# A change to a kernel

A Trainium2 kernel in raw Bass. Each change is traced through the code before it is run; then its result is given, and at the end why.

## The inputs

From the reference program:

~~~python
kernel_name = 'mk_adaln_ffn_d2_seqx_r8_380e8b'
~~~

The reference program's inputs, by name, type and shape:

~~~text
x: float32 [128, 32, 512]
cond_128: float32 [128, 128]
fside_S_0: float32 [32]
L0_cond_W0: float32 [128, 128]
L0_cond_b0: float32 [128]
L0_cond_W1: float32 [128, 128]
L0_cond_b1: float32 [128]
L0_cond_W2: float32 [128, 8]
L0_cond_b2: float32 [8]
L0_cond_weight: float32 [8, 32, 32, 1]
L0_cond_bias_k: float32 [8, 32]
L0_ffn_W_base: float32 [512, 512]
L0_ffn_b_base: float32 [512]
L0_ffn_lora_A: float32 [16, 8, 512]
L0_ffn_lora_B: float32 [16, 512, 8]
L0_ffn_router_W: float32 [16, 512]
L0_ffn_router_b: float32 [16]
L0_ffn_domain_prior: float32 [16]
L0_ffn_active: int32 [4]
L1_cond_weight: float32 [32, 8, 9]
L1_cond_c_weight: float32 [32, 128]
L1_ffn_base_W: float32 [512, 512]
L1_ffn_gate_W: float32 [28, 512]
L1_ffn_lora_A: float32 [28, 8, 512]
L1_ffn_lora_B: float32 [28, 512, 8]
~~~

## The kernel

This version passes the check below. Parts that the changes do not touch are left out, as marked.

~~~python
import numpy as np
import concourse.bass as bass
from concourse import mybir
from contextlib import ExitStack
P = 128
BATCH, CH, D = 128, 32, 512
BT = P // CH
NT = BATCH // BT
HC = D // P
NPH, NQ = 4, D // 4
GROUPS, GC, TAPS = 4, 8, 9
CG = BT * GROUPS
WIN = 12
KIM = WIN * GC
KC = KIM + BT
NQP = NQ + 2
E0, ACT0, R = 16, 4, 8
L0N = ACT0 * R
ZS = R + 1
Z0N = ACT0 * ZS
E1 = 28
L1N = E1 * R
H1N = L1N + E1
HB = L1N // 2
K1 = HB
K0 = 3 * L0N + 5
MK = 8
UA = 3
PHASED_OUT = True
SCALING = 2.0
EPS = 1e-12
UNROLL, LAG = 4, 2
C_COND, C_W0, C_W1, C_W2, C_B2, C_B0, C_B1, C_FS, C_CW = 0, 128, 256, 384, 392, 400, 401, 402, 434
C_END = C_CW + CH
class Tile:
    def __init__(self, i, c):
        self.i, self.c = i, c
    def __add__(self, n):
        return Tile(self.i, self.c + n)
    def n(self):
        return self.c if self.i is None else self.i * UNROLL + self.c
    def mod(self, m):
        return self.c % m
    def over(self, m):
        return self.c // m if self.i is None else self.i * (UNROLL // m) + self.c // m
    def count(self, of=1, part=1):
        return self.c * of + part if self.i is None else self.i * (UNROLL * of) + (self.c * of + part)
    def live(self):
        return self.i is not None or 0 <= self.c < NT
def steps(engine, step, first, last, loop_from, loops):
    for c in range(first, loop_from):
        step(Tile(None, c))
    with engine.Fori(0, loops) as i:
        for u in range(UNROLL):
            step(Tile(i, loop_from + u))
    for c in range(loop_from + loops * UNROLL, last + 1):
        step(Tile(None, c))
def build(nc, x, xt, pack, kw, rows_a, rows_b, router, active, b_base, w0, w1, a1, b1, wc, out):
    f32, f32r, i32, u32 = mybir.dt.float32, mybir.dt.float32r, mybir.dt.int32, mybir.dt.uint32
    ALU = mybir.AluOpType
    ACT = mybir.ActivationFunctionType
    X = mybir.AxisListType.X
    ctx = ExitStack()
    with ctx:
        def sb(name, shape, dt=f32):
            return ctx.enter_context(nc.sbuf_tensor(name, shape, dt))
        def pb(name, banks=1):
            return ctx.enter_context(nc.psum_tensor(name, [P, banks * 512], f32))
        def sem(name):
            return ctx.enter_context(nc.semaphore(name))
        scratch = nc.dram_tensor("x1_scratch", (NT, P, NPH, NQP), f32, kind="Internal").ap()
# ... lines 72 to 74 left out
        b1_sb = sb("b1_sb", [K1, 2, D])
        rt_sb = sb("rt_sb", [1, 2, E0])
        act_sb = sb("act_sb", [1, ACT0], i32)
        b0_raw = sb("b0_raw", [K0, D])
        w_sb = sb("w_sb", [P, HC, D])
        a1_sb = sb("a1_sb", [P, HC, H1N])
# ... lines 81 to 85 left out
        a1_hi = sb("a1_hi", [P, HC, H1N], f32r)
        a1_lo = sb("a1_lo", [P, HC, H1N], f32r)
        b0_round = sb("b0_round", [K0, D], f32r)
        b0_stack = sb("b0_stack", [K0, D], f32r)
        b1_hi = sb("b1_hi", [K1, 2, D], f32r)
        b1_lo = sb("b1_lo", [K1, 2, D], f32r)
        mix = sb("mix", [P, NT, P])
        mix_raw = sb("mix_raw", [P, CH // BT * BATCH])
        ident = sb("ident", [P, P])
# ... lines 95 to 139 left out
        win = sb("win", [KC, 2, CG, NQ])
# ... lines 141 to 159 left out
        p_u, p_y0, p_chy, p_t = pb("p_u", 2), pb("p_y0", 2), pb("p_chy", 3), pb("p_t")
        p_cv, p_h1, p_y1 = p_chy[:, 0:512], p_chy[:, 512:1024], p_chy[:, 1024:1536]
        p_mix = p_chy[:, 512:1536]
        p_g1t = p_t[0:K1, 0:2 * P].rearrange("p (a n) -> p a n", a=2)
        p_g0t = p_t[0:K0, 2 * P:3 * P]
        NY = D // 2
        ZA, ZB, ZE = 512 - Z0N - NY, 512, 512 + NY
        HALVES = {"a": (slice(ZA, ZB), slice(0, Z0N + NY)), "b": (slice(ZB, ZE), slice(Z0N + NY, Z0N + D))}
        p_z0 = p_y0[:, ZA:ZA + Z0N]
        p_x1 = p_y0[:, ZA + Z0N:ZE]
        ld_pack, ld_kw, ld_rows_a, ld_rows_b, ld_rt = sem("ld_pack"), sem("ld_kw"), sem("ld_rows_a"), sem("ld_rows_b"), sem("ld_rt")
        ld_act, ld_w1 = sem("ld_act"), sem("ld_w1")
        ld_w0 = [sem(f"ld_w0_{c}") for c in range(HC)]
        ld_a1, ld_b1, ld_wc = sem("ld_a1"), sem("ld_b1"), sem("ld_wc")
# ... lines 174 to 178 left out
        zeroed_id, ident_done, ones_done = sem("zeroed_id"), sem("ident_done"), sem("ones_done")
        iotas_done, mix_zeroed, x1_padded = sem("iotas_done"), sem("mix_zeroed"), sem("x1_padded")
        batch_rows_done, batch_rows_0, lomask_0, lomask_1, lomask_2, lomask_done = sem("batch_rows_done"), sem("batch_rows_0"), sem("lomask_0"), sem("lomask_1"), sem("lomask_2"), sem("lomask_done")
# ... lines 182 to 186 left out
        beta1_moved, wc_beta_done = sem("beta1_moved"), sem("wc_beta_done")
        mix_mm, mix_act_done, mix_dve_done = sem("mix_mm"), sem("mix_act_done"), sem("mix_dve_done")
        raw_act_done, mix_rest_done = sem("raw_act_done"), sem("mix_rest_done")
        iota_e_done, a0_done, a0_hi_done, a0_lo_done = sem("iota_e_done"), sem("a0_done"), sem("a0_hi_done"), sem("a0_lo_done")
        ident_r_done = sem("ident_r_done")
        ones_r_done, w0_hi_dve, rsw0_mm, rsw0_done = sem("ones_r_done"), sem("w0_hi_dve"), sem("rsw0_mm"), sem("rsw0_done")
        w0_hi_act, w0_lo_done = sem("w0_hi_act"), sem("w0_lo_done")
        w1_hi_done, w1_lo_done = sem("w1_hi_done"), sem("w1_lo_done")
        a1_hi_done, a1_lo_done = sem("a1_hi_done"), sem("a1_lo_done")
        b0_round_done, b0_done = sem("b0_round_done"), sem("b0_done")
        b1_hi_done, b1_lo_done = sem("b1_hi_done"), sem("b1_lo_done")
# ... lines 198 to 201 left out
        rsw0b_done = sem("rsw0b_done")
        xt_hi_done, xt_lo_done, mixt_hi_done, mixt_lo_done = sem("xt_hi_done"), sem("xt_lo_done"), sem("mixt_hi_done"), sem("mixt_lo_done")
        u_mm, u_hi_done, u_lo_done = ({h: sem(f"{name}_{h}") for h in "ab"} for name in ("u_mm", "u_hi_done", "u_lo_done"))
        mixed_mm, vact_done, vrow_mm, copied_b = sem("mixed_mm"), sem("vact_done"), sem("vrow_mm"), sem("copied_b")
# ... lines 206 to 220 left out
        def is_last(tile):
            return tile.i is None and tile.c == NT - 1
        def at(tile, c):
            return tile.i is None and tile.c == c
        def y1_bank(tile):
            return p_u[:, 0:512] if is_last(tile) else p_y1
        def after(eng, semaphore, tile, ahead=0, of=1, part=1):
            t = tile + ahead
            if t.live():
                eng.wait_ge(semaphore, t.count(of, part))
        def after_dma(eng, semaphores, tile, ahead=0, count=16):
            t = tile + ahead
            if t.live():
                m = len(semaphores)
                eng.wait_ge(semaphores[t.mod(m)], (t.over(m) + 1) * count)
# ... lines 236 to 239 left out
        def by_phases(a):
            return a[:].rearrange("p (a r o) -> p a r o", r=NPH, o=GC)
        def by_group(a):
            return a.rearrange("p r (a o) -> p a r o", o=GC)
        def mix_blocks(tiles, n, b):
            rows = slice(b * CH, (b + 1) * CH)
            return (mix[rows, tiles, b * CH + n:(b + 1) * CH:BT],
                    p_mix[n * CH:(n + 1) * CH, :].rearrange("p (m t b) -> p t b m", b=BT, t=NT)[:, tiles, b])
        RAW = CH // BT * BATCH // 2
        def raw_blocks(n, b):
            rows = slice(b * CH, (b + 1) * CH)
            return (mix[rows, REST, b * CH + n:(b + 1) * CH:BT],
                    mix_raw[n * CH:(n + 1) * CH, :].rearrange("p (m t b) -> p t b m", b=BT, t=NT)[:, REST, b])
        def by_slot(z):
            return z.rearrange("p (s n) -> p s n", n=ZS)
        FIRST, REST = slice(0, UNROLL), slice(UNROLL, NT)
        W0_ORDER = (0, 2, 1, 3)
        MIX_FIRST, MIX_REST = BT * BT // 2, BT * BT
        @block.sync
        def _(sp):
            def load_w0(c):
                sp.dma_start(w_sb[:, c, :], w0[:, c * D:(c + 1) * D]).then_inc(ld_w0[c], 16)
            def load_xt(t):
                sp.dma_start(xt_sb[:, t % 4, :], xt[t]).then_inc(xt_loaded[t % 4], 16)
# ... lines 264 to 266 left out
            for c in W0_ORDER:
                load_w0(c)
            sp.dma_start(rows_sb[:], rows_a.rearrange("p (c e n) -> p c e n", c=HC, e=E0)).then_inc(ld_rows_a, 16)
            sp.wait_ge(kw_zeroed, 1)
            sp.dma_start(kw_sb[0:MK], kw).then_inc(ld_kw, 16)
# ... lines 272 to 274 left out
            for k in range(ACT0):
                expert = sp.value_load(act_sb[0:1, k:k + 1], min_val=0, max_val=E0 - 1)
                sp.dma_start(b0_raw[k * R:(k + 1) * R], rows_b[bass.ds(expert, 1)].rearrange("e (r d) -> (e r) d", r=R)
                             ).then_inc(ld_rows_b, 16)
            for n in range(2):
                sp.dma_start(b0_raw[3 * L0N + 3 + n:3 * L0N + 4 + n], b_base).then_inc(copied_b, 16)
            sp.dma_start(x_sb[:, 0, :], x_v[0]).then_inc(x_loaded[0], 16)
            sp.wait_ge(w0_lo_done, HC)
            sp.dma_start(w_sb[:], w1.rearrange("p (c d) -> p c d", c=HC)).then_inc(ld_w1, 16)
            sp.dma_start(a1_sb[:], a1.rearrange("p (c n) -> p c n", c=HC)).then_inc(ld_a1, 16)
            load_xt(3)
            sp.wait_ge(ld_rows_b, 16 * ACT0)
            for n in range(1, 3):
                sp.dma_start(b0_raw[n * L0N:(n + 1) * L0N], b0_raw[0:L0N]).then_inc(copied_b, 16)
            sp.wait_ge(beta1_done, 1)
            for b in range(BT):
                sp.dma_start(beta1_rows[KIM + b:KIM + b + 1], beta1[b:BATCH:BT, :]).then_inc(beta1_moved, 16)
            sp.dma_start(x_sb[:, 1, :], x_v[1]).then_inc(x_loaded[1], 16)
            sp.wait_ge(xt_lo_done, 1)
            load_xt(4)
            for n in range(2):
                sp.dma_start(wc_sb[0:KIM, n], wc.rearrange("k (g n) -> k g n", g=GROUPS)).then_inc(ld_wc, 16)
            b1_v = b1.rearrange("p (a d) -> p a d", a=2)
            sp.dma_start(b1_sb[:], b1_v).then_inc(ld_b1, 16)
            def step(s):
                if (s + -1).live():
                    v = s + -1
                    after_dma(sp, x1_stored, v)
                    after(sp, cv_mm, v, -2)
                    for j in range(WIN // NPH):
                        rows = slice(j * NPH * GC, (j + 1) * NPH * GC)
                        sp.dma_start(win[rows, v.mod(2)], windows[v.n()][:, :, j:j + NQ]).then_inc(win_loaded[v.mod(2)], 16)
                if (s + 2).live():
                    after(sp, x1_done, s, -2)
                    sp.dma_start(x_sb[:, (s + 2).mod(4), :], x_v[(s + 2).n()]).then_inc(x_loaded[(s + 2).mod(4)], 16)
                if (s + 5).live():
                    t = s + 5
                    after(sp, xt_lo_done, t, -4)
                    sp.dma_start(xt_sb[:, t.mod(4), :], xt[t.n()]).then_inc(xt_loaded[t.mod(4)], 16)
                if (s + -3).live():
                    v = s + -3
                    after(sp, y_done, v)
                    sp.dma_start(out_v[v.n()], y_sb[:, v.mod(2), :]).then_inc(y_stored[v.mod(2)], 16)
                if s.live():
                    after(sp, x1_done, s)
                    sp.dma_start(scratch[s.n()], x1[:, s.mod(4)]).then_inc(x1_stored[s.mod(4)], 16)
            steps(sp, step, 0, NT + 2, 3, 6)
            for n in range(2):
                sp.wait_ge(y_stored[n], 16 * NT // 2)
        @block.gpsimd
        def _(pool):
            pool.memset(ident[:], 0.0).then_inc(zeroed_id, 1)
            pool.iota(iota_e_i[:], pattern=[[1, E1]], base=0, channel_multiplier=0).then_inc(iotas_done, 1)
            pool.wait_ge(zeroed_id, 1)
            pool.affine_select(out=ident[:], in_=ident[:], compare_op=ALU.not_equal, fill=1.0, base=0,
                               pattern=[[-1, P]], channel_multiplier=1).then_inc(ident_done, 1)
            pool.memset(kw_sb[:], 0.0).then_inc(kw_zeroed, 1)
            pool.memset(att_t[:], 0.0).then_inc(att_t_zeroed, 1)
# ... lines 333 to 343 left out
            def zero_mix(groups):
                for n in groups:
                    pool.memset(mix[:, n * UNROLL:(n + 1) * UNROLL, :], 0.0).then_inc(mix_zeroed, 1)
            zero_mix(range(0, 3))
            pool.wait_ge(ld_act, 16)
# ... lines 349 to 359 left out
            def z_row(t):
                after(pool, z0_done, t, -2)
                pool.tensor_tensor(z_add[:, t.mod(2)], rs0[:], beta0[:, t.n(), :].to_broadcast([P, Z0N]), ALU.mult).then_inc(z_mul_done, 1)
                after(pool, z_mul_done, t)
                logits = z_add[:, t.mod(2)].rearrange("p (s n) -> p s n", n=ZS)[:, :, R]
                pool.tensor_tensor(logits, logits, vrow[:], ALU.add).then_inc(z_add_done, 1)
                after(pool, z_add_done, t)
            pool.wait_ge(beta0_done, 1)
            pool.wait_ge(rs0_done, 1)
            pool.wait_ge(vrow_done, 1)
            z_row(Tile(None, 0))
            def step(s):
                if s.live():
                    if at(s, 0):
                        pool.wait_ge(beta5_done, 1)
                    after(pool, wc_beta_done, s, -1)
                    after(pool, g0_tr, s, -1)
                    pool.tensor_copy(g0s[:, 3 * L0N:K0], beta5[:, s.n(), :]).then_inc(g0_beta_done, 1)
                    after(pool, g0_beta_done, s)
                    if (s + 1).live():
                        z_row(s + 1)
                    if at(s, 1):
                        pool.wait_ge(raw_act_done, 2)
                        pool.wait_ge(mix_zeroed, NT // UNROLL)
                        for n in range(BT):
                            for b in range(BT):
                                pool.tensor_copy(*raw_blocks(n, b)).then_inc(mix_rest_done, 1)
                                pool.wait_ge(mix_rest_done, n * BT + b + 1)
                if s.live():
                    if at(s, 0):
                        pool.wait_ge(beta1_moved, 16 * BT)
                    after(pool, g0_beta_done, s)
                    after(pool, cv_mm, s, -2)
                    pool.tensor_copy(wc_sb[KIM:KC, s.mod(2)].rearrange("b g (r o) -> b g r o", r=NPH),
                                     beta1_rows[KIM:KC, s.n(), :].rearrange("b (g o) -> b g o", g=GROUPS).unsqueeze(2)
                                     .to_broadcast([BT, GROUPS, NPH, GC])).then_inc(wc_beta_done, 1)
                if at(s, 1):
                    pool.wait_ge(b1_hi_done, 1)
                    pool.wait_ge(wc_beta_done, 2)
                    for n in range(BT):
                        a, cols = n // 2, slice(n % 2 * NY, (n % 2 + 1) * NY)
                        pool.tensor_tensor(b1_lo[:, a, cols], b1_sb[:, a, cols], b1_hi[:, a, cols].bitcast(f32), ALU.subtract).then_inc(b1_lo_done, 1)
                        pool.wait_ge(b1_lo_done, n + 1)
            steps(pool, step, 0, NT + 1, 3, 6)
        @block.scalar
        def _(act):
            act.dma_start(rt_sb[:], router.rearrange("p (a e) -> p a e", a=2)).then_inc(ld_rt, 16)
            def xt_high(t):
                after_dma(act, xt_loaded, t)
                after(act, u_mm["a"], t, -2)
                after(act, u_mm["b"], t, -2)
                nc.scalar.copy(xt_hi[:, t.mod(2)], xt_sb[:, t.mod(4)]).then_inc(xt_hi_done, 1)
            def mix_high(t):
                if t.i is None and t.c in (0, UNROLL):
                    if t.c == 0:
                        act.wait_ge(mix_act_done, MIX_FIRST)
                        act.wait_ge(mix_dve_done, MIX_FIRST)
                    else:
                        act.wait_ge(mix_rest_done, MIX_REST)
                after(act, mixed_mm, t, -4)
                nc.scalar.copy(mix_hi[:, t.mod(4)], mix[:, t.n(), :]).then_inc(mixt_hi_done, 1)
            def u_high(t, half):
                banks, cols = HALVES[half]
                after(act, u_mm[half], t)
                after(act, mixed_mm, t, -4)
                nc.scalar.copy(u_hi[:, t.mod(4), cols], p_u[:, banks]).then_inc(u_hi_done[half], 1)
            def mix_copies(tiles, ns):
                for n in ns:
                    for b in range(BT):
                        nc.scalar.copy(*mix_blocks(tiles, n, b)).then_inc(mix_act_done, 1)
            def w0_high(c):
                act.wait_ge(ld_w0[c], 16)
                nc.scalar.copy(w0_hi[:, c, Z0N:Z0N + D], w_sb[:, c]).then_inc(w0_hi_act, 1)
            act.wait_ge(eps_done, 1)
            nc.scalar.activation(prior_log[:], prior[:], ACT.Ln).then_inc(vlog_done, 1)
            act.wait_ge(u1_mm, 1)
            nc.scalar.activation(m1[:], p_mlp, ACT.Gelu, bias=pack_sb[:, C_B0:C_B0 + 1]).then_inc(m1_done, 1)
            act.wait_ge(u2_mm, 1)
            nc.scalar.activation(m2[:], p_mlp, ACT.Gelu, bias=pack_sb[:, C_B1:C_B1 + 1]).then_inc(m2_done, 1)
            act.wait_ge(am_max_done, 1)
            nc.scalar.activation(am_exp[:], am[:], ACT.Exp, bias=am_max[:], accum_out=am_sum[:]).then_inc(am_exp_done, 1)
            w0_high(1)
            w0_high(3)
            first, second, third = (Tile(None, t) for t in range(3))
            xt_high(second)
            act.wait_ge(a0_done, ACT0)
            nc.scalar.copy(w0_hi[:, :, 0:Z0N], a0[:]).then_inc(a0_hi_done, 1)
            act.wait_ge(ident_done, 1)
            nc.scalar.copy(win[KIM:KC, 1].rearrange("k (b g) q -> k b (g q)", g=GROUPS),
                           ident[KIM:KC, KIM:KC].unsqueeze(2).to_broadcast([BT, BT, GROUPS * NQ])).then_inc(batch_rows_done, 1)
            u_high(first, "b")
            act.wait_ge(mix_zeroed, 1)
            act.wait_ge(mix_mm, 1)
            mix_copies(FIRST, range(BT // 2))
            u_high(first, "a")
            mix_high(first)
            act.wait_ge(rsw0_mm, 1)
            nc.scalar.copy(b0_raw[3 * L0N:3 * L0N + 3, NY:D], p_rsw0["b"][3 * L0N:3 * L0N + 3]).then_inc(rsw0b_done, 1)
            xt_high(third)
            u_high(second, "b")
            act.wait_ge(rs0_done, 1)
            nc.scalar.copy(b0_raw[3 * L0N:3 * L0N + 3, 0:NY], p_rsw0["a"][3 * L0N:3 * L0N + 3]).then_inc(rsw0_done, 1)
            act.wait_ge(rsw0_done, 1)
            act.wait_ge(rsw0b_done, 1)
            act.wait_ge(ld_rows_b, 16 * ACT0)
            act.wait_ge(copied_b, 16 * 4)
            nc.scalar.copy(b0_round[:], b0_raw[:]).then_inc(b0_round_done, 1)
            mix_high(second)
            def step(s):
                if (s + -3).live():
                    after(act, g1_tr, s, -3)
                    nc.scalar.copy(g1t_hi[:], p_g1t).then_inc(g1t_hi_done, 1)
                def c1_high(v):
                    after(act, c1_tr, v)
                    after(act, y1_mm, v, -2)
                    nc.scalar.copy(by_group(c1_hi[:, v.mod(2)]), by_phases(c1)).then_inc(c1_hi_done, 1)
                def z0_exponent(v):
                    after(act, z0_nmax_done, v)
                    nc.scalar.activation(z0_exp[:], by_slot(z0[:])[:, :, R], ACT.Exp, bias=z0_nmax[:],
                                         accum_out=z0_sum[:]).then_inc(z0_exp_done, 1)
                def g0t_copied(v):
                    after(act, g0_tr, v)
                    nc.scalar.copy(g0t[:], p_g0t).then_inc(g0t_done, 1)
                def t_exponent(v):
                    after(act, ntop_done, v)
                    nc.scalar.activation(t_exp[:], top[:, 0:2], ACT.Exp, bias=ntop[:],
                                         accum_out=t_sum[:]).then_inc(t_exp_done, 1)
                def w1_high(n):
                    half = slice(n * HC // 2, (n + 1) * HC // 2)
                    act.wait_ge(ld_w1, 16)
                    nc.scalar.copy(w1_hi[:, half], w_sb[:, half]).then_inc(w1_hi_done, 1)
                def raw_copied(n):
                    half = slice(n * RAW, (n + 1) * RAW)
                    nc.scalar.copy(mix_raw[:, half], p_mix[:, half]).then_inc(raw_act_done, 1)
                if at(s, 0):
                    z0_exponent(s)
                    raw_copied(0)
                    u_high(s + 1, "a")
                    xt_high(s + 3)
                    u_high(s + 2, "b")
                    g0t_copied(s)
                    raw_copied(1)
                    u_high(s + 2, "a")
                    xt_high(s + 4)
                    mix_high(s + 2)
                elif at(s, 1):
                    u_high(s + 2, "b")
                    z0_exponent(s)
                    u_high(s + 2, "a")
                    act.wait_ge(ld_a1, 16)
                    nc.scalar.copy(a1_hi[:], a1_sb[:]).then_inc(a1_hi_done, 1)
                    xt_high(s + 4)
                    u_high(s + 3, "b")
                    w1_high(0)
                    u_high(s + 3, "a")
                    g0t_copied(s)
                    mix_high(s + 2)
                    w1_high(1)
                elif at(s, 2):
                    u_high(s + 3, "b")
                    act.wait_ge(ld_b1, 16)
                    nc.scalar.copy(b1_hi[:], b1_sb[:]).then_inc(b1_hi_done, 1)
                    c1_high(s + -LAG)
                    u_high(s + 3, "a")
                    z0_exponent(s)
                    xt_high(s + 4)
                    t_exponent(s + -LAG)
                    g0t_copied(s)
                    act.wait_ge(mix_zeroed, NT // UNROLL)
                    mix_high(s + 2)
                else:
                    if (s + -LAG).live() and not is_last(s + -LAG):
                        c1_high(s + -LAG)
# ... lines 533 to 553 left out
        def _(dve):
            V = nc.vector
# ... lines 556 to 560 left out
            V.tensor_scalar(prior[:], rt_sb[:, 1], EPS, None, ALU.add).then_inc(eps_done, 1)
            dve.wait_ge(ident_done, 1)
            V.tensor_copy(ident_r[:], ident[:]).then_inc(ident_r_done, 1)
            dve.wait_ge(iotas_done, 1)
            V.tensor_copy(iota_e[:], iota_e_i[:]).then_inc(iota_e_done, 1)
            V.tensor_copy(win[KIM:KC, 0].rearrange("k (b g) q -> k b (g q)", g=GROUPS),
                          ident[KIM:KC, KIM:KC].unsqueeze(2).to_broadcast([BT, BT, GROUPS * NQ])).then_inc(batch_rows_0, 1)
            def xt_low(t):
                after(dve, xt_hi_done, t)
                V.tensor_tensor(xt_lo[:, t.mod(2)], xt_sb[:, t.mod(4)], xt_hi[:, t.mod(2)].bitcast(f32),
                                ALU.subtract).then_inc(xt_lo_done, 1)
            first, second, third = (Tile(None, t) for t in range(3))
            def mix_low(t, wait=None):
                after(dve, mixt_hi_done, t)
                if wait is not None:
                    wait()
                V.tensor_tensor(mix_lo[:, t.mod(4)], mix[:, t.n(), :], mix_hi[:, t.mod(4)].bitcast(f32),
                                ALU.subtract).then_inc(mixt_lo_done, 1)
            def w0_high(c, n):
                dve.wait_ge(ld_w0[c], 16)
                V.tensor_copy(w0_hi[:, c, Z0N:Z0N + D], w_sb[:, c]).then_inc(w0_hi_dve, 1)
                dve.wait_ge(w0_hi_dve, n)
            def w0_low(c):
                V.tensor_tensor(w0_lo[:, c, Z0N:Z0N + D], w_sb[:, c], w0_hi[:, c, Z0N:Z0N + D].bitcast(f32),
                                ALU.subtract).then_inc(w0_lo_done, 1)
            def u_low(t, half):
                banks, cols = HALVES[half]
                after(dve, u_hi_done[half], t)
                V.tensor_tensor(u_lo[:, t.mod(4), cols], p_u[:, banks], u_hi[:, t.mod(4), cols].bitcast(f32),
                                ALU.subtract).then_inc(u_lo_done[half], 1)
            def mix_copies(tiles, ns):
                for n in ns:
                    for b in range(BT):
                        V.tensor_copy(*mix_blocks(tiles, n, b)).then_inc(mix_dve_done, 1)
            def w1_low(n):
                half = slice(n * HC // 2, (n + 1) * HC // 2)
                dve.wait_ge(w1_hi_done, n + 1)
                V.tensor_tensor(w1_lo[:, half], w_sb[:, half], w1_hi[:, half].bitcast(f32),
                                ALU.subtract).then_inc(w1_lo_done, 1)
            after_dma(dve, xt_loaded, first)
            V.tensor_copy(xt_hi[:, 0], xt_sb[:, 0]).then_inc(xt_hi_done, 1)
# ... lines 602 to 623 left out
            w0_low(3)
            dve.wait_ge(beta0_mm, 1)
            V.tensor_copy(beta0[:, :, 0], p_beta0).then_inc(beta0_done, 1)
            dve.wait_ge(a0_hi_done, 1)
            V.tensor_tensor(w0_lo[:, :, 0:Z0N], a0[:], w0_hi[:, :, 0:Z0N].bitcast(f32), ALU.subtract).then_inc(a0_lo_done, 1)
            xt_low(second)
            u_low(first, "b")
            dve.wait_ge(mix_zeroed, 1)
            dve.wait_ge(mix_mm, 1)
            mix_copies(FIRST, range(BT // 2, BT))
            u_low(first, "a")
            mix_low(first)
            dve.wait_ge(vrow_mm, 1)
            V.tensor_copy(vrow[:], p_vrow).then_inc(vrow_done, 1)
            dve.wait_ge(zrow_mm, 1)
            V.tensor_copy(rs0[:], p_rs0).then_inc(rs0_done, 1)
            dve.wait_ge(beta0_done, 1)
            V.tensor_copy(beta5[:, :, 0].bitcast(f32r), beta0[:, :, 0]).then_inc(beta5_hi, 1)
            dve.wait_ge(beta5_hi, 1)
            V.tensor_tensor(beta5[:, :, 1], beta0[:, :, 0], beta5[:, :, 0], ALU.subtract).then_inc(beta5_lo, 1)
            dve.wait_ge(beta5_lo, 1)
            dve.wait_ge(beta5_ones, 1)
            V.tensor_copy(beta5[:, :, 2], beta5[:, :, 0]).then_inc(beta5_done, 1)
            u_low(second, "b")
            def step(s):
                def output(v):
                    after(dve, y1_mm, v)
                    after_dma(dve, y_stored, v, -2)
                    V.tensor_tensor(y_sb[:, v.mod(2), :].rearrange("p (f q) -> p f q", f=NPH),
                                    y1_bank(v).rearrange("p (f q) -> p f q", f=NPH), x1[:, v.mod(4), :, 1:1 + NQ],
                                    ALU.add).then_inc(y_done, 1)
                def residual(v):
                    after(dve, y0_mm, v)
                    after_dma(dve, x_loaded, v)
                    after_dma(dve, x1_stored, v, -4)
                    V.tensor_tensor(x1[:, v.mod(4), :, 1:1 + NQ], p_x1.rearrange("p (f q) -> p f q", q=NQ),
                                    x_sb[:, v.mod(4), :].rearrange("p (f q) -> p f q", f=NPH), ALU.add).then_inc(x1_done, 1)
                def c1_transposed(v):
                    after(dve, cv_mm, v)
                    after(dve, c1_hi_done, v, -1)
                    after(dve, c1_lo_done, v, -1)
                    V.transpose(c1[:], p_cv).then_inc(c1_tr, 1)
                def c1_low(v):
                    after(dve, c1_hi_done, v)
                    V.tensor_tensor(by_group(c1_lo[:, v.mod(2)]), by_phases(c1),
                                    by_group(c1_hi[:, v.mod(2)].bitcast(f32)), ALU.subtract).then_inc(c1_lo_done, 1)
                def g1t_low(v):
                    after(dve, g1t_hi_done, v)
                    V.tensor_tensor(g1t_lo[:], p_g1t, g1t_hi[:].bitcast(f32), ALU.subtract).then_inc(g1t_lo_done, 1)
                def z0_logits(v):
                    after(dve, z0_mm, v)
                    after(dve, z_add_done, v)
                    V.tensor_tensor(z0[:], p_z0, z_add[:, v.mod(2), :], ALU.add).then_inc(z0_done, 1)
                    after(dve, z0_done, v)
                    V.tensor_reduce(z0_nmax[:], by_slot(z0[:])[:, :, R], X, ALU.max, negate=True).then_inc(z0_nmax_done, 1)
                def g0_scaled(v):
                    after(dve, z0_exp_done, v)
                    V.reciprocal(z0_rec[:], z0_sum[:]).then_inc(z0_rec_done, 1)
                    after(dve, z0_rec_done, v)
                    V.tensor_scalar(alpha[:], z0_exp[:], z0_rec[:], SCALING, ALU.mult, ALU.mult).then_inc(alpha_done, 1)
                    after(dve, alpha_done, v)
                    V.tensor_tensor(g0[:].rearrange("p (s r) -> p s r", r=R), by_slot(z0[:])[:, :, 0:R],
                                    alpha[:].unsqueeze(2).to_broadcast([P, ACT0, R]), ALU.mult).then_inc(g0_done, 1)
                    after(dve, g0_done, v)
                    after(dve, g0_tr, v, -1)
                    V.tensor_copy(g0s[:, 0:3 * L0N].rearrange("p (a n) -> p a n", n=L0N)[:, 0:3:2, :],
                                  g0[:].unsqueeze(1).to_broadcast([P, 2, L0N])).then_inc(g0_hi_done, 1)
                    after(dve, g0_hi_done, v)
                    V.tensor_tensor(g0s[:, L0N:2 * L0N], g0[:], g0s[:, 0:L0N].bitcast(f32), ALU.subtract).then_inc(g0_lo_done, 1)
                ahead = at(s, NT - 2) or is_last(s)
                early = at(s, 0) or at(s, 1)
                if at(s, 0):
# ... lines 696 to 698 left out
                    u_low(s + 1, "a")
                    dve.wait_ge(b0_round_done, 1)
                    dve.wait_ge(lomask_done, 1)
                    V.scalar_tensor_tensor(b0_stack[:], b0_round[:].bitcast(f32), minus_lo_row[0:K0], b0_raw[:],
# ... lines 703 to 709 left out
                elif at(s, 1):
                    z0_logits(s)
                    u_low(s + 2, "b")
                    g0_scaled(s)
                    u_low(s + 2, "a")
                    mix_low(s + 1)
                    u_low(s + 3, "b")
                    xt_low(s + 4)
                    dve.wait_ge(a1_hi_done, 1)
                    V.tensor_tensor(a1_lo[:], a1_sb[:], a1_hi[:].bitcast(f32), ALU.subtract).then_inc(a1_lo_done, 1)
                    u_low(s + 3, "a")
                    w1_low(0)
                elif at(s, 2):
                    u_low(s + 3, "b")
                    residual(s + -1)
                    c1_transposed(s + -LAG)
                    c1_low(s + -LAG)
                    w1_low(1)
                    z0_logits(s)
                    u_low(s + 3, "a")
                    g0_scaled(s)
                    mix_low(s + 1)
                else:
                    if (s + -LAG).live() and not is_last(s + -LAG):
# ... lines 734 to 805 left out
        def _(pe):
            mm = nc.tensor.matmul
            def hi_passes(psum, operands, start):
                for n, (lhs_hi, _, rhs_hi, rhs_lo) in enumerate(operands):
                    mm(psum, lhs_hi, rhs_hi, start=start and n == 0, stop=False)
                    mm(psum, lhs_hi, rhs_lo, start=False, stop=False)
            def lo_passes(psum, operands, stop):
                for n, (_, lhs_lo, rhs_hi, _) in enumerate(operands):
                    last = mm(psum, lhs_lo, rhs_hi, start=False, stop=stop and n == len(operands) - 1)
                return last
            def column_sums(psum, rows, hi, lo):
                for c in range(HC):
                    mm(psum, ones_r[:, 0:rows], hi[:, c], start=c == 0, stop=False)
                    last = mm(psum, ones_r[:, 0:rows], lo[:, c], start=False, stop=c == HC - 1)
                return last
            def u_operands(t, cols):
                slot = t.mod(2)
                return [(xt_hi[:, slot, c * P:(c + 1) * P], xt_lo[:, slot, c * P:(c + 1) * P], w0_hi[:, c, cols], w0_lo[:, c, cols])
                        for c in range(HC)]
            def u_half(t, half):
                banks, cols = HALVES[half]
                after(pe, xt_hi_done, t)
                after(pe, u_lo_done[half], t, -1)
                hi_passes(p_u[:, banks], u_operands(t, cols), True)
                after(pe, xt_lo_done, t)
                lo_passes(p_u[:, banks], u_operands(t, cols), True).then_inc(u_mm[half], 1)
            pe.wait_ge(ones_done, 1)
            def keep_busy(n):
                for _ in range(n):
                    mm(p_u[:, 0:P], ones[:], ones[:], start=True, stop=True)
# ... lines 836 to 849 left out
            def first_chunk(n):
                c = W0_ORDER[n]
                pe.wait_ge(w0_lo_done, n + 1)
                hi_passes(p_u[:, banks], u_operands(first, cols)[c:c + 1], n == 0)
# ... lines 854 to 880 left out
            u_half(first, "a")
            pe.wait_ge(vact_done, ACT0)
            mm(p_vrow, ones[0:1, :], vact[:], start=True, stop=True).then_inc(vrow_mm, 1)
            pe.wait_ge(beta1_done, 1)
            _, cols = HALVES["a"]
            column_sums(p_cv[:, 0:Z0N + NY], P, w0_hi[:, :, cols], w0_lo[:, :, cols]).then_inc(zrow_mm, 1)
            u_half(Tile(None, 1), "b")
            def step(s):
                def mixing(v):
# ... lines 890 to 896 left out
                    for half in "ab":
                        banks, cols = HALVES[half]
                        ops = [(mix_hi[:, slot], mix_lo[:, slot], u_hi[:, slot, cols], u_lo[:, slot, cols])]
                        hi_passes(p_y0[:, banks], ops, True)
                        lo_passes(p_y0[:, banks], ops, half == "a").then_inc(z0_mm if half == "a" else mixed_mm, 1)
                def transpose_g0(v):
                    after(pe, g0_lo_done, v)
                    after(pe, g0_beta_done, v)
                    if at(v, 0):
                        pe.wait_ge(beta0_done, 1)
                        pe.wait_ge(ident_r_done, 1)
                    mm(p_g0t, g0s[:], ident_r[:], start=True, stop=True).then_inc(g0_tr, 1)
                def low_rank_0(v):
                    after(pe, g0t_done, v)
                    if at(v, 0):
                        pe.wait_ge(b0_done, 1)
                    mm(p_y0[:, ZA + Z0N:ZB], g0t[:], b0_stack[:, 0:NY], start=False, stop=True, skip_group_check=True)
                    mm(p_y0[:, ZB:ZE], g0t[:], b0_stack[:, NY:D], start=False, stop=True).then_inc(y0_mm, 1)
                def conv(v):
                    after_dma(pe, win_loaded, v, 0, 16 * (WIN // NPH))
                    after(pe, c1_tr, v, -1)
                    after(pe, wc_beta_done, v)
                    if at(v, 0):
                        pe.wait_ge(ld_wc, 32)
                        pe.wait_ge(batch_rows_done, 1)
                        pe.wait_ge(batch_rows_0, 1)
                        pe.wait_ge(rsw0_done, 1)
                    for g in range(GROUPS):
                        for j in range(P // CH):
                            rows = slice(j * CH, (j + 1) * CH)
                            last = mm(p_cv[rows, :].rearrange("p (b g m) -> p b g m", b=BT, g=GROUPS)[:, :, g], wc_sb[:, v.mod(2), g, :],
                                      win[:, v.mod(2)].rearrange("p (b g) q -> p b g q", g=GROUPS)[:, :, g, rows],
                                      start=True, stop=True)
                    last.then_inc(cv_mm, 1)
                def transpose_g1(v):
                    after(pe, g1_done, v)
                    after(pe, g1t_lo_done, v, -1)
                    if at(v, 0):
                        pe.wait_ge(rsw0b_done, 1)
                    for a in range(2):
                        last = nc.tensor.transpose(p_g1t[:, a, :], g1[:, a, :], ident[:])
                    last.then_inc(g1_tr, 1)
                def low_rank_1(v, between=lambda: None):
                    ranks = [(g1t_hi[:, a, :], g1t_lo[:, a, :], b1_hi[:, a, :], b1_lo[:, a, :]) for a in range(2)]
                    after(pe, g1t_hi_done, v)
                    hi_passes(y1_bank(v), ranks, False)
                    after(pe, g1t_lo_done, v)
                    between()
                    lo_passes(y1_bank(v), ranks, True).then_inc(y1_mm, 1)
                def lows_1(v):
                    lows = [(c1_hi[:, v.mod(2), c, :], c1_lo[:, v.mod(2), c, :], a1_hi[:, c, :], a1_lo[:, c, :]) for c in range(HC)]
                    after(pe, c1_hi_done, v)
                    after(pe, g1_done, v, -1)
                    if at(v, 0):
                        pe.wait_ge(a1_lo_done, 1)
                        pe.wait_ge(mix_act_done, MIX_FIRST)
                        pe.wait_ge(mix_dve_done, MIX_FIRST)
                        pe.wait_ge(raw_act_done, 2)
                    hi_passes(p_h1[:, 0:H1N], lows, True)
                    after(pe, c1_lo_done, v)
                    lo_passes(p_h1[:, 0:H1N], lows, True).then_inc(h1_mm, 1)
                def base_1(v, between=lambda: None):
                    full = [(c1_hi[:, v.mod(2), c, :], c1_lo[:, v.mod(2), c, :], w1_hi[:, c, :], w1_lo[:, c, :]) for c in range(HC)]
                    if at(v, 0):
                        pe.wait_ge(w1_lo_done, 2)
                    elif not is_last(v):
                        after(pe, y_done, v, -1)
                    hi_passes(y1_bank(v), full, True)
                    between()
                    lo_passes(y1_bank(v), full, False)
# ... lines 967 to 1035 left out
                        u_half(t, "a")
                        low_rank_0(s)
                    base_1(s + -LAG)
                    conv(s + -1)
                    transpose_g1(s + -LAG)
                if at(s, 2):
                    pe.wait_ge(b1_lo_done, BT)
            steps(pe, step, 0, NT + 1, 3, 6)
def by_phase(a):
    return np.ascontiguousarray(a.reshape(*a.shape[:-1], NQ, NPH).swapaxes(-1, -2)).reshape(a.shape)
def lay_out(i):
    f = np.float32
    pack = np.zeros((P, C_END), f)
# ... lines 1049 to 1064 left out
    a1 = np.concatenate([i["L1_ffn_lora_A"].reshape(L1N, D), i["L1_ffn_gate_W"]], 0).T.reshape(NQ, NPH * H1N)
    b1 = by_phase(i["L1_ffn_lora_B"].transpose(0, 2, 1).reshape(L1N, D)).reshape(2, HB, D).transpose(1, 0, 2)
# ... lines 1067 to 1081 left out
def kernel(**inputs):
    import concourse.bacc as bacc
    from concourse.bass_utils import run_bass_kernel_spmd
    arrays = lay_out({k: np.asarray(v) for k, v in inputs.items()})
    nc = bacc.Bacc("TRN2", target_bir_lowering=False, num_devices=1)
    args = {n: nc.dram_tensor(f"in_{n}", a.shape, mybir.dt.from_np(a.dtype), kind="ExternalInput").ap()
            for n, a in arrays.items()}
    out = nc.dram_tensor("out", (BATCH, CH, D), mybir.dt.float32, kind="ExternalOutput").ap()
    build(nc, out=out, **args)
    r = run_bass_kernel_spmd(nc, [{f"in_{n}": a for n, a in arrays.items()}], core_ids=[0])
    phased = r.results[0]["out"].reshape(BATCH, CH, NPH, NQ)
    return np.ascontiguousarray(phased.swapaxes(-1, -2)).reshape(BATCH, CH, D)
~~~

## The check

Each version is built for the chip and then run in the instruction-level simulator with its race detector on. The run must end, and the outputs must be finite and agree with the reference within bounds. A version can fail by a data race, a semaphore race, a deadlock, NaN or inf, wrong values, a read of memory that it has not written, or a refusal by the build. The simulator fills memory that was never written with NaN and refuses most reads of bytes that still belong to an earlier tile.

## Change 1, to the kernel above

~~~diff
--- before.py
+++ after.py
@@ -281,7 +281,7 @@
             sp.dma_start(x_sb[:, 0, :], x_v[0]).then_inc(x_loaded[0], 16)
             sp.wait_ge(w0_lo_done, HC)
             sp.dma_start(w_sb[:], w1.rearrange("p (c d) -> p c d", c=HC)).then_inc(ld_w1, 16)
-            sp.dma_start(a1_sb[:], a1.rearrange("p (c n) -> p c n", c=HC)).then_inc(ld_a1, 16)
+            sp.dma_start(b1_sb[:], b1.rearrange("p (a d) -> p a d", a=2)).then_inc(ld_b1, 16)
             load_xt(3)
             sp.wait_ge(ld_rows_b, 16 * ACT0)
             for n in range(1, 3):
@@ -294,8 +294,6 @@
             load_xt(4)
             for n in range(2):
                 sp.dma_start(wc_sb[0:KIM, n], wc.rearrange("k (g n) -> k g n", g=GROUPS)).then_inc(ld_wc, 16)
-            b1_v = b1.rearrange("p (a d) -> p a d", a=2)
-            sp.dma_start(b1_sb[:], b1_v).then_inc(ld_b1, 16)
             def step(s):
                 if (s + -1).live():
                     v = s + -1
@@ -364,6 +362,13 @@
                 logits = z_add[:, t.mod(2)].rearrange("p (s n) -> p s n", n=ZS)[:, :, R]
                 pool.tensor_tensor(logits, logits, vrow[:], ALU.add).then_inc(z_add_done, 1)
                 after(pool, z_add_done, t)
+            def late_mix(blocks):
+                for k in blocks:
+                    pool.tensor_copy(*raw_blocks(k // BT, k % BT)).then_inc(mix_rest_done, 1)
+                    pool.wait_ge(mix_rest_done, k + 1)
+            pool.wait_ge(mix_zeroed, NT // UNROLL)
+            pool.wait_ge(raw_act_done, 2)
+            late_mix(range(0, 2))
             pool.wait_ge(beta0_done, 1)
             pool.wait_ge(rs0_done, 1)
             pool.wait_ge(vrow_done, 1)
@@ -378,13 +383,12 @@
                     after(pool, g0_beta_done, s)
                     if (s + 1).live():
                         z_row(s + 1)
-                    if at(s, 1):
-                        pool.wait_ge(raw_act_done, 2)
-                        pool.wait_ge(mix_zeroed, NT // UNROLL)
-                        for n in range(BT):
-                            for b in range(BT):
-                                pool.tensor_copy(*raw_blocks(n, b)).then_inc(mix_rest_done, 1)
-                                pool.wait_ge(mix_rest_done, n * BT + b + 1)
+                    if at(s, 0):
+                        late_mix(range(2, 6))
+                    elif at(s, 1):
+                        late_mix(range(6, 12))
+                    elif at(s, 2):
+                        late_mix(range(12, MIX_REST))
                 if s.live():
                     if at(s, 0):
                         pool.wait_ge(beta1_moved, 16 * BT)
@@ -393,13 +397,6 @@
                     pool.tensor_copy(wc_sb[KIM:KC, s.mod(2)].rearrange("b g (r o) -> b g r o", r=NPH),
                                      beta1_rows[KIM:KC, s.n(), :].rearrange("b (g o) -> b g o", g=GROUPS).unsqueeze(2)
                                      .to_broadcast([BT, GROUPS, NPH, GC])).then_inc(wc_beta_done, 1)
-                if at(s, 1):
-                    pool.wait_ge(b1_hi_done, 1)
-                    pool.wait_ge(wc_beta_done, 2)
-                    for n in range(BT):
-                        a, cols = n // 2, slice(n % 2 * NY, (n % 2 + 1) * NY)
-                        pool.tensor_tensor(b1_lo[:, a, cols], b1_sb[:, a, cols], b1_hi[:, a, cols].bitcast(f32), ALU.subtract).then_inc(b1_lo_done, 1)
-                        pool.wait_ge(b1_lo_done, n + 1)
             steps(pool, step, 0, NT + 1, 3, 6)
         @block.scalar
         def _(act):
@@ -427,6 +424,9 @@
                 for n in ns:
                     for b in range(BT):
                         nc.scalar.copy(*mix_blocks(tiles, n, b)).then_inc(mix_act_done, 1)
+            def raw_copied(n):
+                half = slice(n * RAW, (n + 1) * RAW)
+                nc.scalar.copy(mix_raw[:, half], p_mix[:, half]).then_inc(raw_act_done, 1)
             def w0_high(c):
                 act.wait_ge(ld_w0[c], 16)
                 nc.scalar.copy(w0_hi[:, c, Z0N:Z0N + D], w_sb[:, c]).then_inc(w0_hi_act, 1)
@@ -436,6 +436,7 @@
             nc.scalar.activation(m1[:], p_mlp, ACT.Gelu, bias=pack_sb[:, C_B0:C_B0 + 1]).then_inc(m1_done, 1)
             act.wait_ge(u2_mm, 1)
             nc.scalar.activation(m2[:], p_mlp, ACT.Gelu, bias=pack_sb[:, C_B1:C_B1 + 1]).then_inc(m2_done, 1)
+            act.dma_start(a1_sb[:], a1.rearrange("p (c n) -> p c n", c=HC)).then_inc(ld_a1, 16)
             act.wait_ge(am_max_done, 1)
             nc.scalar.activation(am_exp[:], am[:], ACT.Exp, bias=am_max[:], accum_out=am_sum[:]).then_inc(am_exp_done, 1)
             w0_high(1)
@@ -444,27 +445,24 @@
             xt_high(second)
             act.wait_ge(a0_done, ACT0)
             nc.scalar.copy(w0_hi[:, :, 0:Z0N], a0[:]).then_inc(a0_hi_done, 1)
-            act.wait_ge(ident_done, 1)
-            nc.scalar.copy(win[KIM:KC, 1].rearrange("k (b g) q -> k b (g q)", g=GROUPS),
-                           ident[KIM:KC, KIM:KC].unsqueeze(2).to_broadcast([BT, BT, GROUPS * NQ])).then_inc(batch_rows_done, 1)
+            act.wait_ge(ld_a1, 16)
+            nc.scalar.copy(a1_hi[:], a1_sb[:]).then_inc(a1_hi_done, 1)
+            act.wait_ge(mix_mm, 1)
+            raw_copied(0)
+            raw_copied(1)
             u_high(first, "b")
             act.wait_ge(mix_zeroed, 1)
-            act.wait_ge(mix_mm, 1)
             mix_copies(FIRST, range(BT // 2))
             u_high(first, "a")
             mix_high(first)
             act.wait_ge(rsw0_mm, 1)
             nc.scalar.copy(b0_raw[3 * L0N:3 * L0N + 3, NY:D], p_rsw0["b"][3 * L0N:3 * L0N + 3]).then_inc(rsw0b_done, 1)
             xt_high(third)
+            act.wait_ge(ld_b1, 16)
+            nc.scalar.copy(b1_hi[:], b1_sb[:]).then_inc(b1_hi_done, 1)
             u_high(second, "b")
             act.wait_ge(rs0_done, 1)
             nc.scalar.copy(b0_raw[3 * L0N:3 * L0N + 3, 0:NY], p_rsw0["a"][3 * L0N:3 * L0N + 3]).then_inc(rsw0_done, 1)
-            act.wait_ge(rsw0_done, 1)
-            act.wait_ge(rsw0b_done, 1)
-            act.wait_ge(ld_rows_b, 16 * ACT0)
-            act.wait_ge(copied_b, 16 * 4)
-            nc.scalar.copy(b0_round[:], b0_raw[:]).then_inc(b0_round_done, 1)
-            mix_high(second)
             def step(s):
                 if (s + -3).live():
                     after(act, g1_tr, s, -3)
@@ -488,17 +486,19 @@
                     half = slice(n * HC // 2, (n + 1) * HC // 2)
                     act.wait_ge(ld_w1, 16)
                     nc.scalar.copy(w1_hi[:, half], w_sb[:, half]).then_inc(w1_hi_done, 1)
-                def raw_copied(n):
-                    half = slice(n * RAW, (n + 1) * RAW)
-                    nc.scalar.copy(mix_raw[:, half], p_mix[:, half]).then_inc(raw_act_done, 1)
                 if at(s, 0):
                     z0_exponent(s)
-                    raw_copied(0)
+                    act.wait_ge(rsw0_done, 1)
+                    act.wait_ge(rsw0b_done, 1)
+                    act.wait_ge(ld_rows_b, 16 * ACT0)
+                    act.wait_ge(copied_b, 16 * 4)
+                    nc.scalar.copy(b0_round[:], b0_raw[:]).then_inc(b0_round_done, 1)
+                    mix_high(s + 1)
                     u_high(s + 1, "a")
                     xt_high(s + 3)
                     u_high(s + 2, "b")
                     g0t_copied(s)
-                    raw_copied(1)
+                    w1_high(0)
                     u_high(s + 2, "a")
                     xt_high(s + 4)
                     mix_high(s + 2)
@@ -506,23 +506,21 @@
                     u_high(s + 2, "b")
                     z0_exponent(s)
                     u_high(s + 2, "a")
-                    act.wait_ge(ld_a1, 16)
-                    nc.scalar.copy(a1_hi[:], a1_sb[:]).then_inc(a1_hi_done, 1)
+                    w1_high(1)
                     xt_high(s + 4)
                     u_high(s + 3, "b")
-                    w1_high(0)
                     u_high(s + 3, "a")
                     g0t_copied(s)
                     mix_high(s + 2)
-                    w1_high(1)
                 elif at(s, 2):
                     u_high(s + 3, "b")
-                    act.wait_ge(ld_b1, 16)
-                    nc.scalar.copy(b1_hi[:], b1_sb[:]).then_inc(b1_hi_done, 1)
                     c1_high(s + -LAG)
                     u_high(s + 3, "a")
                     z0_exponent(s)
                     xt_high(s + 4)
+                    act.wait_ge(ident_done, 1)
+                    nc.scalar.copy(win[KIM:KC, 1].rearrange("k (b g) q -> k b (g q)", g=GROUPS),
+                                   ident[KIM:KC, KIM:KC].unsqueeze(2).to_broadcast([BT, BT, GROUPS * NQ])).then_inc(batch_rows_done, 1)
                     t_exponent(s + -LAG)
                     g0t_copied(s)
                     act.wait_ge(mix_zeroed, NT // UNROLL)
@@ -627,9 +625,11 @@
             dve.wait_ge(a0_hi_done, 1)
             V.tensor_tensor(w0_lo[:, :, 0:Z0N], a0[:], w0_hi[:, :, 0:Z0N].bitcast(f32), ALU.subtract).then_inc(a0_lo_done, 1)
             xt_low(second)
+            dve.wait_ge(a1_hi_done, 1)
+            V.tensor_tensor(a1_lo[:], a1_sb[:], a1_hi[:].bitcast(f32), ALU.subtract).then_inc(a1_lo_done, 1)
             u_low(first, "b")
             dve.wait_ge(mix_zeroed, 1)
-            dve.wait_ge(mix_mm, 1)
+            dve.wait_ge(raw_act_done, 2)
             mix_copies(FIRST, range(BT // 2, BT))
             u_low(first, "a")
             mix_low(first)
@@ -644,6 +644,8 @@
             dve.wait_ge(beta5_lo, 1)
             dve.wait_ge(beta5_ones, 1)
             V.tensor_copy(beta5[:, :, 2], beta5[:, :, 0]).then_inc(beta5_done, 1)
+            dve.wait_ge(b1_hi_done, 1)
+            V.tensor_tensor(b1_lo[:], b1_sb[:], b1_hi[:].bitcast(f32), ALU.subtract).then_inc(b1_lo_done, 1)
             u_low(second, "b")
             def step(s):
                 def output(v):
@@ -715,16 +717,14 @@
                     mix_low(s + 1)
                     u_low(s + 3, "b")
                     xt_low(s + 4)
-                    dve.wait_ge(a1_hi_done, 1)
-                    V.tensor_tensor(a1_lo[:], a1_sb[:], a1_hi[:].bitcast(f32), ALU.subtract).then_inc(a1_lo_done, 1)
+                    w1_low(0)
                     u_low(s + 3, "a")
-                    w1_low(0)
+                    w1_low(1)
                 elif at(s, 2):
                     u_low(s + 3, "b")
                     residual(s + -1)
                     c1_transposed(s + -LAG)
                     c1_low(s + -LAG)
-                    w1_low(1)
                     z0_logits(s)
                     u_low(s + 3, "a")
                     g0_scaled(s)
@@ -918,9 +918,10 @@
                     after(pe, wc_beta_done, v)
                     if at(v, 0):
                         pe.wait_ge(ld_wc, 32)
-                        pe.wait_ge(batch_rows_done, 1)
                         pe.wait_ge(batch_rows_0, 1)
                         pe.wait_ge(rsw0_done, 1)
+                    if at(v, 1):
+                        pe.wait_ge(batch_rows_done, 1)
                     for g in range(GROUPS):
                         for j in range(P // CH):
                             rows = slice(j * CH, (j + 1) * CH)
@@ -1039,7 +1040,7 @@
                     conv(s + -1)
                     transpose_g1(s + -LAG)
                 if at(s, 2):
-                    pe.wait_ge(b1_lo_done, BT)
+                    pe.wait_ge(b1_lo_done, 1)
             steps(pe, step, 0, NT + 1, 3, 6)
 def by_phase(a):
     return np.ascontiguousarray(a.reshape(*a.shape[:-1], NQ, NPH).swapaxes(-1, -2)).reshape(a.shape)
~~~

### Trace

**1. Hunks in order.**
- SP: the slot of the `a1_sb` load now loads `b1_sb` (`ld_b1`), and the later b1 load goes.
- Pool: the 16 `raw_blocks` copies into `mix[:, REST]` split into `late_mix` 0–1 (prologue), 2–5, 6–11 and 12–15 (steps 0, 1, 2). Pool's `b1_lo` subtracts go.
- ACT prologue: gains the a1 DMA, `a1_hi`, `raw_copied(0/1)` and `b1_hi`. It loses the `win[KIM:KC, 1]` copy, `b0_round` and `mix_high(second)`.
- ACT steps: step 0 gains `b0_round`, `mix_high(s + 1)` and `w1_high(0)`; step 1 has `w1_high(1)` earlier; step 2 gains the win slot 1 rows.
- DVE: `a1_lo` and `b1_lo` in the prologue; `raw_act_done` replaces `mix_mm`; both `w1_low` in step 1.
- PE: `batch_rows_done` awaited at v=1; `b1_lo_done` awaited at 1, not 4.

**2. Loads of b1 and a1.** `b1_sb` and `a1_sb` are separate tensors, each with one load. The b1 load still sits behind `sp.wait_ge(w0_lo_done, HC)`, which DVE's `w0_low` calls satisfy, ending with `w0_low(3)` before any new DVE wait. `ld_b1` reaches 16 once, and ACT waits for 16. The a1 DMA is issued by ACT, a legal queue, and `act.wait_ge(ld_a1, 16)` precedes the read. The Trainium skill's DMA page says the full 16 means that all data landed. Both reads are covered.

**3. `p_mix` in PSUM.** `p_mix` is `p_chy` columns 512–1535, banks 1 and 2. `mix_raw` is 8*128 = 1024 wide and RAW is 512, so each `raw_copied` reads one bank on all partitions. Is the data there? `act.wait_ge(mix_mm, 1)` now stands before `raw_copied(0)`. The FIRST blocks, read under that same count, have m = 0..7 at stride 128, hence span both banks and all four row groups. The matmuls themselves are left out.

Could DVE collide with ACT? The Trainium skill's PSUM page says that two engines in one bank and quadrant at once raise an error, reads against reads included. DVE now waits `raw_act_done >= 2` before `mix_copies`, so it starts after both ACT reads. Then ACT takes n = 0, 1 (rows 0–63) and DVE n = 2, 3 (rows 64–127): different quadrants. PE's shown work in between, `column_sums(p_cv...)`, is in bank 0. `hi_passes(p_h1...)` at v=0 still waits both mix counts and `raw_act_done` 2. No collision in the printed lines.

**4. Pool copies.** Blocks k = 0..15 map to (k//4, k%4): (0,0) first, (1,1) at k=5, (3,3) last. The count reaches k+1 each time and ends at `MIX_REST` = 16. The prologue first waits `mix_zeroed` for NT/UNROLL = 8. Only groups 0–2 are zeroed in view; nothing printed later in Pool zeroes the rest, and `zero_mix` is Pool's, so the rest belongs in omitted lines 349–359, which precede this wait. Writes go to tiles 4–31, while ACT and DVE copy and read tiles 0–3 meanwhile: disjoint bytes. `mix_raw` is read after `raw_act_done` 2.

**5. Does the Pool prologue close a cycle?** Pool needs ACT's two raw copies. ACT before them needs `a0_done`, `ld_a1` and `mix_mm`. No shown Pool instruction after this point feeds them: z_row feeds `z_add_done`, used first by DVE's step 0. PE's `mix_mm` is in omitted lines before `u_half(first, "a")`. The `first` halves have no live `u_lo_done` wait, so `u_high(first, "b")` standing behind `mix_mm` on ACT does not block them. The printed order is acyclic.

**6. Late consumer.** ACT `mix_high(4)` at step 2 waits `mix_rest_done` 16. Pool reaches blocks 12–15 at s=2 after `g0_tr` for tile 1 (2), `g0_beta_done` 3 and z_row(3), which needs `z0_done` for tile 1. ACT before `mix_high(4)` needs `g0t_copied(2)`, whose `g0_beta_done` for tile 2 Pool issues before `late_mix`. Pool's wait on `cv_mm` of tile 0 comes after the blocks. This finishes.

**7. DVE prologue.** `a1_lo` waits `a1_hi_done`. ACT produces it right after `a0_hi_done`, on which DVE already waited, needing only `ld_a1`. `b1_lo` waits `b1_hi_done`. ACT before it needs `mix_dve_done` 8 (DVE `mix_copies`, earlier in DVE's order), `rsw0_mm`, `xt_high(third)` (`u_mm` of tile 0) and `ld_b1`. None comes from a later DVE instruction. `b1_lo` is [112, 2, 512] in one instruction with one increment, and PE's wait is now 1. `low_rank_1`, whose first result ACT's (s + -3) work precedes with `g1t_hi`, runs after that wait at the end of s=2. The counts agree.

**8. Moved `b0_round` and `mix_high(second)`.** ACT step 0 starts with `z0_exponent(0)`, which needs `z0_mm` 1 (mixing of tile 0, using `mix_high(first)`) and `z_add_done` 1 from Pool. Then come `rsw0_done`, `rsw0b_done`, `ld_rows_b` 64 and `copied_b` 64: two base rows plus two copies, 4*16. DVE's visible wait on `b0_round_done` is after `u_low(s + 1, "a")`, which needs ACT's `u_high(1, "a")`; ACT issues it just after `mix_high(1)`, with no DVE wait on `b0_stack` between. Could DVE lines 696–698 hold `mix_low(1)` ahead of `z0_logits(0)`? That would hang, but those lines are left out; steps 1 and 2 both put `mix_low(s + 1)` after `g0_scaled`.

**9. w1.** ACT `w1_high(0)` at step 0 waits `ld_w1`, counting `w1_hi_done` to 1; `w1_high(1)` at step 1 counts to 2. DVE's `w1_low(0)` and `w1_low(1)` in step 1 wait 1 and 2. Between them `u_low(4, "a")` needs `u_high(4, "a")`, which is after `w1_high(1)` on ACT and needs no `w1_low`. `base_1(0)` at s=2 waits `w1_lo_done` 2. Any aliasing of `w1_hi` would be in lines left out.

**10. Win slot 1.** `conv(0)` uses slot 0, guarded by `batch_rows_0`. `conv(1)`, at s=2, waits `batch_rows_done`. Does ACT reach that copy first? Ahead of it at step 2 are `u_high(5, b)`, `c1_high(0)`, `u_high(5, a)`, `z0_exponent(2)` and `xt_high(6)`, needing `u_mm` of tiles 4 and 5, `c1_tr` of tile 0 and `z0_mm` of tile 2. PE issues `u_half(t, "a")` and `low_rank_0(s)` before `conv(s + -1)`. `low_rank_0(2)` already needs `g0t_copied(2)`, behind the win copy on ACT, so that copy must be reachable without `conv(1)`. ACT's remaining input, `ntop_done` of tile 0, comes from tile 0's h1 work. The copy writes partitions 96–99 while window DMAs write rows 0–95: no overlap. Later odd tiles follow in PE order.

**11. Weighing.** No fault is found in the printed lines. The riskiest new access is ACT's early whole-bank read of `p_mix`. It is closed by `act.wait_ge(mix_mm, 1)` in front and DVE's `raw_act_done` 2 behind. The main remaining risk is a hang through an omitted prologue or step 0 line. The forecast is a pass.

Verdict before the run: it passes the check (chance of passing: 83 in 100).

### Result

The version passed the check. It also gave the right result on a Trainium2 chip.

## Why change 1 passed

A near version failed with a data race:

~~~text
PsumBankConflict: PSUM bank conflict (core 0): DVE READ(p_chy) and the earlier Activation READ(p_chy) both use PSUM bank 6, partitions 64-95, and nothing orders them: the earlier instruction is Activation instruction #22 and engine DVE is only synchronized with Activation instructions through #13.
Prior Instruction I-843 : ACT TensorCopy out=[dt.float32@mix_raw_set+512:[[1024, 128], [1, 512]]] in=[dt.float32@p_chy_set+1024:[[1536, 128], [1, 512]]]  update:S[raw_act_done]++1
Current Instruction I-1234 : DVE TensorCopy wait:S[mix_mm]>=1 out=[dt.float32@mix_set+2:[[4096, 32], [128, 4], [4, 8]]] in=[dt.float32@p_chy_set+98816:[[1536, 32], [4, 4], [128, 8]]]  update:S[mix_dve_done]++1
~~~

From that version to this one:

~~~diff
--- before.py
+++ after.py
@@ -450,8 +450,8 @@
             act.wait_ge(mix_mm, 1)
             raw_copied(0)
+            raw_copied(1)
             u_high(first, "b")
             act.wait_ge(mix_zeroed, 1)
             mix_copies(FIRST, range(BT // 2))
-            raw_copied(1)
             u_high(first, "a")
             mix_high(first)
@@ -630,5 +630,5 @@
             u_low(first, "b")
             dve.wait_ge(mix_zeroed, 1)
-            dve.wait_ge(mix_mm, 1)
+            dve.wait_ge(raw_act_done, 2)
             mix_copies(FIRST, range(BT // 2, BT))
             u_low(first, "a")
@@ -919,7 +919,8 @@
                     if at(v, 0):
                         pe.wait_ge(ld_wc, 32)
-                        pe.wait_ge(batch_rows_done, 1)
                         pe.wait_ge(batch_rows_0, 1)
                         pe.wait_ge(rsw0_done, 1)
+                    if at(v, 1):
+                        pe.wait_ge(batch_rows_done, 1)
                     for g in range(GROUPS):
                         for j in range(P // CH):
~~~

The weak place is the early drain of `p_mix`. `raw_copied(0)` and `raw_copied(1)` each read one bank on all 128 partitions, while DVE's `mix_copies(FIRST, range(BT // 2, BT))` reads both banks on partitions 64–127.

`mix_mm` orders PE before each reader but does not order ACT against DVE. The line that does so directly is `dve.wait_ge(raw_act_done, 2)`. After it, ACT's own `mix_copies` use n = 0, 1 (partitions 0–63) and DVE's use n = 2, 3, so the quadrants differ.

In the near version DVE's waits before these copies were `mix_zeroed`, `mix_mm` and, through `u_low(first, "b")`, ACT's `u_high(first, "b")`. None of them covers `raw_copied(1)`, which ACT issued later. Its message pairs ACT I-843, `raw_copied(1)` at `p_chy_set+1024`, with DVE I-1234, block n = 2, b = 0 (98816 = 64 * 1536 + 512), in bank 6, partitions 64–95.

The rule comes from the message and agrees with the Trainium skill's PSUM page: two engines may not access one bank and quadrant at once, reads against reads included. Moving `raw_copied(1)` up lets that wait be met early. The move also puts it ahead of `u_high(first, "b")`, which DVE's `u_low(first, "b")` waits for before its copies, so this pair is ordered by that path as well. The third hunk mends a different fault: `conv(0)` waited for `batch_rows_done`, which ACT signals in step 2 only after `c1_high(0)`, and that needs `conv(0)` itself.

In the kernel before the change, `mix_high(first)` waited `act.wait_ge(mix_dve_done, MIX_FIRST)`, and both raw copies followed it on ACT in step 0.

The trace in hindsight. The forecast was right. Step 3 decided it: it asked whether DVE could collide with ACT, closed that with `raw_act_done >= 2`, and then separated the remaining copies by partitions 0–63 and 64–127. The near version's message confirms that this was the real danger.



Steps 3, 4 and 5 rest in part on left-out lines (the mixing matmuls, the rest of `zero_mix`, the place of `mix_mm`). Step 8 rests on the unseen start of DVE's step 0, and step 10 on which PE branch runs at s = 2. The pass settles that these do not hang in the simulator, and the chip run gave the right result.

To carry over. When a full-partition PSUM drain is moved ahead of copies that another engine makes from the same banks, check for a wait between the two readers themselves; a shared wait on the producing matmul orders neither against the other, and two reads still conflict in one bank and quadrant.
